# A change to a kernel

A Trainium2 kernel in raw Bass. Each change is traced through the code before it is run; then its result is given, and at the end why.

## The inputs

The reference program's inputs, by name, type and shape:

~~~text
x: float32 [384, 1024]
src: int32 [6528]
dst: int32 [6528]
edge_type_5: int32 [6528]
L0_gnn_edge_type_weights: float32 [4]
L0_gnn_wq: float32 [1024, 1024]
L0_gnn_bq: float32 [1024]
L0_gnn_wk: float32 [1024, 1024]
L0_gnn_bk: float32 [1024]
L0_gnn_wv: float32 [1024, 1024]
L0_gnn_bv: float32 [1024]
L0_gnn_wiq: float32 [1024, 1024]
L0_gnn_biq: float32 [1024]
L0_gnn_wik: float32 [1024, 1024]
L0_gnn_bik: float32 [1024]
L0_gnn_wiv: float32 [1024, 1024]
L0_gnn_biv: float32 [1024]
L0_gnn_wo: float32 [1024, 1024]
L0_gnn_bo: float32 [1024]
L0_ffn_clip_x: float32 [1]
L0_ffn_clip_down: float32 [1]
L0_ffn_w_gate: float32 [352, 1024]
L0_ffn_w_up: float32 [352, 1024]
L0_ffn_w_down: float32 [1024, 352]
~~~

## The kernel

This version passes the check below. Parts that the changes do not touch are left out, as marked.

~~~python
from contextlib import ExitStack
import concourse.bass as bass
from concourse import mybir
F32 = mybir.dt.float32
F32R = mybir.dt.float32r
BF16 = mybir.dt.bfloat16
F16 = mybir.dt.float16
I32 = mybir.dt.int32
ALU = mybir.AluOpType
ACT = mybir.ActivationFunctionType
X_AXIS = mybir.AxisListType.X
AXES = (X_AXIS, mybir.AxisListType.XY)
P = 128
N = 384
NT = N // P
C = 1024
KT = C // P
D = 64
HC = C // 2
E = 6528
EPS = 7
EC = 8 * EPS
ONE_HOT = (7, 6)
I_F = 352
I_TILES = [(0, P), (P, P), (2 * P, I_F - 2 * P)]
# ... lines 26 to 31 stand in the diff
MAGIC = 1.5 * 2.0 ** 23
NO_EDGE = -1e30
QMAX = 127.0
LN_EPS = 1e-5
SCALE = 1.0 / D ** 0.5
BIAS_V, BIAS_Q, BIAS_K, BIAS_IQ, BIAS_IK, BIAS_IV = (KT * i for i in range(6))
CODE_LOW = -108
def gnn_ffn(nc, x, weights, biases, bias_o, edge_cols, edge_rows, edge_w, clips,
            w_gate_up, w_down, key_rows, down_scale_row, out):
    with ExitStack() as ctx:
        def sb(name, shape, dt):
            return ctx.enter_context(nc.sbuf_tensor(name, shape, dt))
        def sem(name):
            return ctx.enter_context(nc.semaphore(name))
        X = sb("X", [P, NT, C], F32)
        XT = [sb(f"XT{i}", [P, KT, N], F32R) for i in range(2)]
        AT = [sb(f"AT{i}", [P, KT, N], F32R) for i in range(2)]
        QT = [sb(f"QT{i}", [P, KT, N], F32R) for i in range(2)]
        V2 = sb("V2", [P, NT, C], F32)
        stage = sb("stage", [P, STAGE, C], F32)
# ... lines 52 to 58 stand in the diff
        guT = sb("guT", [P, KT, 2 * I_F], BF16)
        wdT = sb("wdT", [P, IT, C], BF16)
        ident = sb("ident", [P, P], F32)
        wide = sb("wide", [P, 5 * P], BF16)
        tri = sb("tri", [P, P], BF16)
        iota = sb("iota", [P, N], F16)
        ones = sb("ones", [1, P], F32)
        bias = sb("bias", [P, 6 * KT], F32)
        edges = sb("edges", [P, 3, EC], I32)
# ... lines 68 to 74 left out
        clip = sb("clip", [P, 4, 2], F32)
        stats = sb("stats", [P, NT, 2, 6], F32)
        mv = sb("mv", [P, NT, 2], F32)
        rs = sb("rs", [P, 6, NT], F32)
        smx = sb("smx", [P, 4, 2 * NT], F32)
        wsc = sb("wsc", [P, 3, 2 * IT], F32)
        kinds = sb("kinds", [P, 4], F32)
        dsc = sb("dsc", [P, 4, KT], F32)
        ds_row = key_row[0:KT, :]
# ... lines 84 to 90 stand in the diff
        same = scratch[:, 2 * EPS * P:2 * EPS * P + EPS * P // 2].bitcast(BF16).rearrange("p (e j) -> p e j", e=EPS)
        onehot = scratch[:, 0:EPS * N].bitcast(BF16).rearrange("p (e s n) -> p e s n", e=EPS, s=2)
        gu_in = [V2[:, 0:2, HC:C], scratch[:, 0:C].rearrange("p (b c) -> p b c", b=2), V2[:, 0:2, 0:HC]]
        dn_in = [V2[:, 2, HC:HC + I_F], scratch[:, C:C + I_F], V2[:, 2, 0:I_F]]
        at = 2 * EPS * P + EPS * P // 2
        gu_q = scratch[:, at:at + C // 2].bitcast(BF16).rearrange("p (b c) -> p b c", b=2)
        dn_q = scratch[:, at + C // 2:at + C // 2 + I_F // 2].bitcast(BF16)
        SM = [scratch[:, h * NT * N:(h + 1) * NT * N].rearrange("p (t n) -> p t n", t=NT) for h in range(2)]
        mask = scratch[:, 2 * NT * N:3 * NT * N].rearrange("p (t n) -> p t n", t=NT)
        bo_bc = guT[:, :, :].rearrange("p k i -> p (k i)")[:, 0:2 * C].bitcast(F32)
        at = KT * N // 2
        xqT = scratch[:, 0:at].bitcast(BF16).rearrange("p (k n) -> p k n", k=KT)
        hq = scratch[:, at:at + IT * N // 2].bitcast(BF16).rearrange("p (i n) -> p i n", i=IT)
        at += IT * N // 2
        xq = [area.bitcast(BF16).rearrange("p (t c) -> p t c", t=NT)
              for area in (stage[:, 1, 0:NT * HC // 2], scratch[:, at:at + NT * HC // 2])]
        ds_bc = stage[:, 0, :]
        sig, hid = V2[:, :, 0:N], V2[:, :, HC:HC + N]
# ... lines 109 to 115 stand in the diff
            area, at_c = (QT, (c - RING) * C) if c < 7 else (AT, 0)
            return [area[i][:, :, :].rearrange("p k n -> p (k n)")[:, at_c:at_c + C] for i in range(2)]
        def xq_ps(b):
            return PS[:, 4 + b, :].bitcast(BF16)[:, 0:2 * N].rearrange("p (k n) -> p k n", k=2)
        stage_in = [sem(f"stage_in{i}") for i in range(STAGE)]
        w_high = sem("w_high")
        w_low = sem("w_low")
# ... lines 123 to 134 left out
        t_full = sem("t_full")
        t_high = sem("t_high")
        t_low = sem("t_low")
        proj_high = sem("proj_high")
        proj_low = sem("proj_low")
# ... lines 140 to 145 left out
        oh_used = sem("oh_used")
        diag_ready = sem("diag_ready")
        code_full = sem("code_full")
        ffn_in = [sem(f"ffn_in{i}") for i in range(2)]
# ... lines 150 to 159 stand in the diff
        vp_seen = sem("vp_seen")
        vp_low = sem("vp_low")
        o_full = sem("o_full")
        o_high = sem("o_high")
        o_low = sem("o_low")
# ... lines 165 to 172 left out
        wo_full = sem("wo_full")
# ... lines 174 to 198 left out
            def step(self, ins):
                self.link(ins)
                self.join()
        block = ctx.enter_context(nc.Block())
        @block.sync
        def _(sp):
            def load(c, slot):
                sp.dma_start(stage[:, slot, :], weights[bass.ds(c, 1), :, :].rearrange("c p n -> p (c n)")
                             ).then_inc(stage_in[slot], 16)
            def load_ffn(i, j):
                slot = j % 2
                sp.wait_ge(ffn_q, 4 * i + (j + 1))
                buf = 2 if i == 0 and slot == 1 else slot
                if j < IT:
                    sp.dma_start(gu_in[buf], w_gate_up[bass.ds(IT * i + j, 1), :, :].rearrange(
                        "s p (b n) -> p (s b) n", b=2)
                                 ).then_inc(ffn_in[slot], 16)
                sp.dma_start(dn_in[buf], w_down[bass.ds(4 * i + j, 1), :, :].rearrange("s p n -> p (s n)")
                             ).then_inc(ffn_in[slot], 16)
            for t in (0, 2):
                sp.dma_start(X[:, t, :], x[t * P:(t + 1) * P, :]).then_inc(x_in[t], 16)
            for c in range(STAGE):
                load(c, c)
            def chunks(first, last):
                with sp.Fori(first // 2, last // 2) as i:
                    for j in range(2):
                        sp.wait_ge(w_low, 2 * i + (j - 1))
# ... lines 226 to 230 left out
            def keys_and_chunks(first, last):
                with sp.Fori(first, last) as i:
                    for j in range(2):
# ... lines 234 to 236 left out
                        sp.wait_ge(w_low, 2 * i + (j + 3))
                        load(2 * i + (j + 4), j)
            keys_and_chunks(0, 2)
            sp.wait_ge(t_full, KT)
# ... lines 241 to 244 left out
            for s in range(2, 8):
                sp.wait_ge(w_low, s + 9)
# ... lines 247 to 255 left out
            sp.wait_ge(w_low, CHUNKS - 1)
            sp.dma_start(ds_bc, down_scale_row.rearrange("(a n) -> a n", a=1).to_broadcast([P, C])
                         ).then_inc(dsbc_in, 16)
            for m in range(NT):
                for hf in range(2):
                    cs = slice(hf * HC, (hf + 1) * HC)
                    sp.wait_ge(y_out[hf], m + 1)
                    sp.dma_start(out[m * P:(m + 1) * P, cs], X[:, m, cs]).then_inc(out_done, 16)
            sp.wait_ge(out_done, 16 * 2 * NT)
        @block.gpsimd
        def _(pool):
            pool.memset(ident[:, :], 0.0).then_inc(consts, 1)
# ... lines 268 to 274 left out
            pool.affine_select(out=ident[:, :], in_=ident[:, :], compare_op=ALU.not_equal, fill=1.0,
                               base=0, pattern=[[-1, P]], channel_multiplier=1).then_inc(consts, 1)
            pool.affine_select(out=wide[:, 2 * P:3 * P], in_=wide[:, 2 * P:3 * P], compare_op=ALU.not_equal,
                               fill=1.0, base=0, pattern=[[-1, P]], channel_multiplier=1).then_inc(consts, 1)
            pool.affine_select(out=tri[:, :], in_=tri[:, :], compare_op=ALU.is_ge,
                               fill=0.0, base=-1, pattern=[[1, P]], channel_multiplier=-1).then_inc(consts, 1)
            pool.iota(iota_i, pattern=[[1, N]], base=0, channel_multiplier=0).then_inc(consts, 1)
            pool.iota(code_e[:, :], pattern=[[4, EC]], base=CODE_LOW + 127,
# ... lines 283 to 290 stand in the diff
                    pool.wait_ge(bc_in, 16)
                    pool.wait_ge(y_ready, NT)
                if c >= 2:
                    m, hf = (c - 2) // 2, c % 2
                    cs = slice(hf * HC, (hf + 1) * HC)
                    pool.tensor_tensor(X[:, m, cs], X[:, m, cs], bo_bc[:, cs], ALU.add).then_inc(bo_added, 1)
            with pool.Fori(0, 6) as i:
                for j in range(4):
                    low(4 * i + (CIV + j), j)
            for c in range(CPAIR, CPAIR + 4):
                low(c, c % RING)
            def spare_low(c):
                pool.wait_ge(w_high, c + 1)
# ... lines 304 to 326 stand in the diff
            for c in range(53, CHUNKS):
                spare_low(c)
            for t in range(0, 2 * NT, 2):
                pool.wait_ge(d_scaled, t + 1)
                pool.tensor_tensor(X[:, t // 2, 0:HC], X[:, t // 2, 0:HC], V2[:, t // 2, 0:HC], ALU.add
                                   ).then_inc(y_out[0], 1)
        @block.scalar
        def _(act):
            chain = Chain(act, act_chain)
            act.dma_start(X[:, 1, :], x[P:2 * P, :]).then_inc(x_in[1], 16)
            act.dma_start(edge_row[:, :, :], edge_rows).then_inc(edges_in, 16)
            act.dma_start(edges[:, :, :], edge_cols).then_inc(edges_in, 16)
            act.dma_start(bias[:, :], biases).then_inc(small_in, 16)
# ... lines 340 to 343 left out
            act.dma_start(bo_bc, bias_o.rearrange("(a n) -> a n", a=1).to_broadcast([P, C])).then_inc(bc_in, 16)
            act.wait_ge(consts, 10)
            chain.step(act.activation(rs[:, 4, :], kinds[:, 0:NT], ACT.Sqrt))
            def high(c2, c, slot):
                act.wait_ge(stage_in[slot % STAGE], 16 * (c2 + 1))
                act.wait_ge(w_used, c + 1)
                act.activation(ring[0][:, slot, :], stage[:, slot % STAGE, :], ACT.Copy).then_inc(w_high, 1)
            def spare_high(c):
                act.wait_ge(stage_in[c % STAGE], 16 * (c // 2 + 1))
                act.wait_ge(w_used, RING + (CO if c == CHUNKS - 1 else CO - 1))
                act.activation(wo_chunk(c - CO)[0], stage[:, c % STAGE, :], ACT.Copy).then_inc(w_high, 1)
            def t_take(tau, bank, dst):
                act.wait_ge(t_full, tau + 1)
                act.activation(dst, PS[:, bank, 0:N], ACT.Copy).then_inc(t_high, 1)
# ... lines 358 to 364 left out
            def early(dst, chunk0, bias0):
                with act.Fori(0, 2) as i:
                    for j in range(4):
                        high(2 * i + ((chunk0 + AHEAD + j) // 2), 4 * i + (chunk0 + AHEAD + j), (j + AHEAD) % RING)
                        act.wait_ge(w_used, 4 * i + (RING + chunk0 + j + 1))
                        act.activation(dst[0][:, bass.ds(4 * i + j, 1), :].rearrange("p k n -> p (k n)"),
                                       PS[:, PROJ + j % 2, 0:N], ACT.Identity,
                                       bias=bias[:, bass.ds(4 * i + (bias0 + j), 1)]).then_inc(proj_high, 1)
# ... lines 373 to 375 left out
            with act.Fori(0, 2) as i:
                for j in range(4):
                    high(2 * i + ((CIV + AHEAD + j) // 2), 4 * i + (CIV + AHEAD + j), (j + AHEAD) % RING)
                    if j == 3:
                        act.wait_ge(w_used, 4 * i + (RING + CIV + 4))
# ... lines 381 to 385 left out
                    if j < IT:
                        i0, iw = I_TILES[j]
                        act.activation(guT[:, :, bass.ds(I_F * i + i0, iw)], gu_ps[:, :, 0:iw], ACT.Copy)
                    for t, (_, iw) in enumerate(I_TILES):
                        ins = act.activation(wdT[0:iw, t, bass.ds(4 * P * i + j * P, P)], dn_ps[0:iw, t, :], ACT.Copy)
                    ins.then_inc(ffn_evac, 1)
            chain.step(act.activation(ew[:, 1, :], ew[:, 0, :], ACT.Abs))
            chain.step(act.activation(ew[:, 2, :], ew[:, 1, :], ACT.Exp, scale=-1.0))
            act.activation(ew[:, 3, :], ew[:, 2, :], ACT.Ln, bias=1.0).then_inc(soft_in, 1)
            act.activation(clip[:, 1, :], clip[:, 0, :], ACT.Exp, scale=-1.0).then_inc(soft_in, 1)
            early(QT, CQ, BIAS_Q)
# ... lines 397 to 464 stand in the diff
                act.wait_ge(var_ready, NT + m + 1)
                act.activation(rs[:, 1, m:m + 1], rs[:, 0, m:m + 1], ACT.Sqrt).then_inc(root_ready, 1)
                act.activation(V2[:, m, :], X[:, m, :], ACT.Identity, bias=nmean[:, m:m + 1]).then_inc(centred, 1)
            chain.step(act.activation(rs[:, 4, :], kinds[:, 0:NT], ACT.Sigmoid))
            act.wait_ge(centred, NT)
            act.wait_ge(x_scaled, 1)
            for hf in range(2):
                for m in range(NT):
                    half = V2[:, m, hf * HC:(hf + 1) * HC]
                    act.activation(half, half, ACT.Copy, scale=rs[:, 5, m:m + 1]).then_inc(t_ready, 1)
# ... lines 475 to 478 left out
            for i, (_, iw) in enumerate(I_TILES):
                act.wait_ge(gu_full, i + 1)
                act.activation(sig[0:iw, i, :], PS[0:iw, GATE[i], 0:N], ACT.Sigmoid,
                               scale=wsc[0:iw, 2, i:i + 1]).then_inc(sig_ready, 1)
            act.wait_ge(h_scale, 1)
            for i, (_, iw) in enumerate(I_TILES):
                act.activation(hid[0:iw, i, :], hid[0:iw, i, :], ACT.Copy,
                               scale=gmx[0:iw, 12:13]).then_inc(ht_ready, 1)
            act.wait_ge(dsbc_in, 16)
            act.activation(ds_bc, ds_bc, ACT.Copy, scale=gmx[:, 10:11]).then_inc(ds_scaled, 1)
        @block.tensor
# ... lines 490 to 496 stand in the diff
                for k in range(KT):
                    ins = pe.transpose(PS[:, k, m * P:(m + 1) * P], V2[:, m, k * P:(k + 1) * P], ident[:, :])
                    if m == NT - 1:
                        ins.then_inc(t_full, 1)
            def passes(outs, lhs, rhs, start, stop):
                for n, (a, b) in enumerate(((0, 0), (0, 1), (1, 0))):
                    ins = pe.matmul(outs, lhs[a], rhs[b], start=start and n == 0, stop=stop and n == 2,
                                    skip_group_check=True)
                return ins
            def begin(c, a):
                pe.wait_ge(w_low, c + 1)
                if a is not None:
                    pe.wait_ge(proj_low, a + 1)
            def part(slot, bank, src, ks, after=None, turned=False):
                w = [ring[i][:, slot, :].rearrange("p (k o) -> p k o", k=KT) for i in range(2)]
                for k in ks:
                    if turned:
                        pe.wait_ge(t_low, k + 3)
                    ins = passes(PS[:, PROJ + bank, 0:N], [w[i][:, k, :] for i in range(2)],
                                 [src[i][:, k, :] for i in range(2)], k == 0, k == KT - 1)
                    if after and k < KT - 1:
                        after(k)
                return ins
            def finish(ins):
                ins.then_inc(w_used, 1)
            def project(c, a, slot, src):
                begin(c, a)
                finish(part(slot, slot % 2, src, range(KT)))
            with pe.Fori(0, 2) as i:
                for j in range(4):
                    begin(4 * i + j, 4 * i + j)
                    pe.wait_ge(t_low, j + 3)
# ... lines 529 to 539 left out
            with pe.Fori(0, 2) as i:
                for j in range(4):
                    pe.wait_ge(w_low, 4 * i + (CIV + j + 1))
                    pe.wait_ge(proj_low, 2 * j + 4)
                    w = [ring[s][:, j, :].rearrange("p (k o) -> p k o", k=2) for s in range(2)]
                    for k2 in range(2):
                        k = 2 * j + k2
                        for m in range(NT):
                            if k == 0:
                                pe.wait_ge(acc_free, NT * i + (m + 1))
                                if m == 2:
                                    pe.wait_ge(proj_low, 7 + 2)
# ... lines 552 to 567 left out
            with pe.Fori(0, 2) as i:
                for j in range(4):
                    first = 2 * sum(ONE_HOT) * i + (sum(ONE_HOT) * (j // 2) + ONE_HOT[0] * (j % 2))
# ... lines 571 to 573 left out
                    finish(part(j, j % 2, XT, range(KT), lambda k: edge(first + k, k) if k < ONE_HOT[j % 2] else None))
            for s in range(NT):
                ins = pe.matmul(PS[:, ACC + s, 0:N], wide[:, 0:P], wide[:, 0:N], start=False, stop=True,
                                skip_group_check=True)
            ins.then_inc(code_full, 1)
            with pe.Fori(0, 2) as i:
                for j in range(4):
# ... lines 581 to 694 stand in the diff
            def reduce_max(n):
                row, all_rows = RED[n]
                for i in range(3):
                    pe.wait_ge(red_t, 3 * n + i + 1)
                    ins = pe.transpose(PS[0:1, row, i * P:(i + 1) * P], gmx[:, 4 * n + i:4 * n + i + 1], ident[:, :])
# ... lines 700 to 706 left out
            def turn_ints(k):
# ... lines 708 to 710 left out
                for k2 in range(2):
                    for m in range(NT):
                        cs = slice((k % 2 * 2 + k2) * P, (k % 2 * 2 + k2 + 1) * P)
# ... lines 714 to 733 left out
            for t in range(2 * NT):
                m, hf = t // 2, t % 2
                for i, (_, iw) in enumerate(I_TILES):
                    if t == 0:
                        pe.wait_ge(hq_ready, i + 1)
                    ins = pe.matmul(PS[:, DOWN[t], :], hq[0:iw, i, m * P:(m + 1) * P],
                                    wdT[0:iw, i, hf * HC:(hf + 1) * HC], start=(i == 0), stop=(i == IT - 1))
                ins.then_inc(d_full, 1)
        @block.vector
        def _(dve):
            chain = Chain(dve, dve_chain)
            dve.sem_inc(t_low, 2)
            dve.sem_inc(proj_low, 2)
            dve.sem_inc(acc_free, NT)
# ... lines 748 to 755 stand in the diff
                chain.join()
                chain.step(dve.bn_aggr(mv[:, m, :], stats[:, m, :, :].rearrange("p a b -> p (a b)")))
                dve.tensor_scalar(rs[:, 0, m:m + 1], mv[:, m, 1:2], LN_EPS, None, ALU.add).then_inc(var_ready, 1)
            def norm(n, m):
# ... lines 760 to 762 left out
                chain.step(dve.scalar_tensor_tensor(two, inv, v, root, ALU.mult, ALU.add))
                chain.step(dve.tensor_scalar(two, two, 0.5, None, ALU.mult))
                chain.step(dve.reciprocal(inv, two))
                dve.tensor_scalar(V2[:, m, :], X[:, m, :], mv[:, m, 0:1], inv,
                                  ALU.subtract, ALU.mult).then_inc(y_ready, 1)
# ... lines 768 to 774 left out
            dve.scalar_tensor_tensor(key_row[:, :], edge_row[:, 0, :], float(N), edge_row[:, 1, :],
                                     ALU.mult, ALU.add).then_inc(keys_made, 1)
            def t_rest(tau, bank, high, low):
                dve.wait_ge(t_high, tau + 1)
                dve.tensor_tensor(low, PS[:, bank, 0:N], high.bitcast(F32), ALU.subtract).then_inc(t_low, 1)
# ... lines 780 to 795 left out
            dve.tensor_scalar(diag[:, :], ident[:, :], 1.75 * 2.0 ** (CODE_LOW - 4), None,
                              ALU.mult).then_inc(diag_ready, 1)
            def tile_low(a, k, b, dst, col):
                dve.wait_ge(proj_high, a + 1)
                at_k = [dst[s][:, bass.ds(k, 1), :].rearrange("p k n -> p (k n)") for s in range(2)]
                dve.scalar_tensor_tensor(at_k[1], PS[:, PROJ + b, 0:N], bias[:, bass.ds(col, 1)],
                                         at_k[0].bitcast(F32), ALU.add, ALU.subtract).then_inc(proj_low, 1)
# ... lines 803 to 835 left out
            base = chain.n
# ... lines 837 to 886 left out
            base = chain.n
            with dve.Fori(0, 4) as w:
                chain.n = 2 * w + base
                tile_low(2 * w + 16, 2 * w, 0, AT, 2 * w + BIAS_K)
                chain.step(dve.tensor_scalar(SM[1], kind, kinds[:, bass.ds(w, 1)], ew[:, 5, bass.ds(w, 1)],
                                             ALU.is_equal, ALU.mult))
                tile_low(2 * w + 17, 2 * w + 1, 1, AT, 2 * w + (BIAS_K + 1))
                chain.step(dve.tensor_tensor(mask, mask, SM[1], ALU.add))
            chain.n = base + 8
            dve.wait_ge(ds_turned, 1)
# ... lines 897 to 972 stand in the diff
                row, all_rows = RED[n]
                dve.wait_ge(red_b, 2 * n + 1)
                dve.tensor_reduce(gmx[0:1, 8:9], PS[0:1, row, 0:3 * P], X_AXIS, ALU.max).then_inc(red_m, 1)
                dve.wait_ge(red_b, 2 * n + 2)
                chain.step(dve.tensor_tensor(gmx[:, 9 + n:10 + n], PS[:, all_rows, 0:1], clip[:, 2, n:n + 1], ALU.mult))
            most, least, over, under = (smx[:, c, :] for c in range(4))
            for m in range(NT):
                mean, inv = mv[:, m, 0:1], rs[:, 2, m:m + 1]
                for hf in range(2):
                    t = 2 * m + hf
# ... lines 983 to 989 stand in the diff
                        chain.link(dve.tensor_reduce(least[:, t:t + 1], X[:, m, cs], X_AXIS, ALU.min))
                chain.join()
                chain.step(dve.bn_aggr(mv[:, m, :], stats[:, m, :, :].rearrange("p a b -> p (a b)")))
                dve.tensor_scalar(nmean[:, m:m + 1], mean, -1.0, None, ALU.mult)
                dve.tensor_scalar(rs[:, 0, m:m + 1], mv[:, m, 1:2], LN_EPS, None, ALU.add).then_inc(var_ready, 1)
                if m == NT - 1:
                    chain.step(dve.tensor_reduce(least[:, t:t + 1], X[:, m, cs], X_AXIS, ALU.min))
# ... lines 997 to 1008 left out
                dve.tensor_tensor(gmx[:, m:m + 1], over[:, m:m + 1], inv, ALU.mult).then_inc(red_t, 1)
            greatest(0)
            chain.step(dve.reciprocal(gmx[:, 11:12], gmx[:, 9:10]))
            dve.tensor_scalar(rs[:, 5, :], rs[:, 2, :], gmx[:, 11:12], None, ALU.mult).then_inc(x_scaled, 1)
            dve.tensor_scalar(wsc[:, 2, :], wsc[:, 1, :], gmx[:, 9:10], 2.0, ALU.mult, ALU.mult).then_inc(scales_ready, 1)
# ... lines 1014 to 1016 left out
            for hf in range(2):
                for m in range(NT):
                    dve.wait_ge(t_ready, NT * hf + m + 1)
                    round_off(V2[:, m, hf * HC:(hf + 1) * HC], xq[hf][:, m, :]).then_inc(xq_ready, 1)
# ... lines 1021 to 1040 left out
            for t in range(2 * NT):
                m, cs = t // 2, slice(t % 2 * HC, (t % 2 + 1) * HC)
                dve.wait_ge(d_full, t + 1)
                dve.tensor_tensor(V2[:, m, cs], PS[:, DOWN[t], :], ds_bc[:, cs], ALU.mult).then_inc(d_scaled, 1)
                if t % 2:
                    dve.wait_ge(d_scaled, t + 1)
                    dve.tensor_tensor(X[:, m, cs], X[:, m, cs], V2[:, m, cs], ALU.add).then_inc(y_out[1], 1)
NAMES = ["x", "weights", "biases", "bias_o", "edge_cols", "edge_rows", "edge_w", "clips",
         "w_gate_up", "w_down"]
def layout(x, src, dst, edge_type_5, L0_gnn_edge_type_weights, L0_gnn_wq, L0_gnn_bq, L0_gnn_wk, L0_gnn_bk,
# ... lines 1051 to 1053 left out
    def tiles(w):
# ... lines 1055 to 1090 left out
~~~

## The check

Each version is built for the chip and then run in the instruction-level simulator with its race detector on. The run must end, and the outputs must be finite and agree with the reference within bounds. A version can fail by a data race, a semaphore race, a deadlock, NaN or inf, wrong values, a read of memory that it has not written, or a refusal by the build. The simulator fills memory that was never written with NaN and refuses most reads of bytes that still belong to an earlier tile.

## Change 1, to the kernel above

~~~diff
--- before.py
+++ after.py
@@ -26,6 +26,7 @@
 IT = len(I_TILES)
 RING = 4
 STAGE = 2
+PIECES = [slice(q * C // 4, (q + 1) * C // 4) for q in range(4)]
 CV, CIV, CQ, CK, CPAIR, CO = 0, 8, 16, 24, 32, 48
 CHUNKS = 56
 AHEAD = 2
@@ -52,7 +53,7 @@
         ring = [sb(f"ring{i}", [P, RING, C], F32R) for i in range(2)]
         scratch = sb("scratch", [P, 3 * NT * N], F32)
         PT = [[sb(f"PT{h}{i}", [P, NT, N], F32R) for i in range(2)] for h in range(2)]
-        Q2 = [sb(f"Q2{i}", [P, N], F32R) for i in range(2)]
+        Q2 = [[sb(f"Q2{b}{i}", [P, N], F32R) for i in range(2)] for b in range(2)]
         K2 = [sb(f"K2{i}", [P, N], F32R) for i in range(2)]
         ROWS = [slice(h * D, h * D + D) for h in range(2)]
         VA = [sb(f"VA{h}", [P, NT, P], F32R) for h in range(2)]
@@ -84,7 +85,11 @@
         gmx = sb("gmx", [P, 13], F32)
         nmean = sb("nmean", [P, NT], F32)
         PS = ctx.enter_context(nc.psum_tensor("PS", [P, 8, HC], F32))
-        PROJ, TPOSE, SCORE, OUT = 0, 2, 4, 6
+        PROJ, TPOSE, OUT = 0, 2, 1
+        def score_bank(p, h, m):
+            return 2 + h * NT + m if p < 7 else 2 + (2 * m + h) % 4
+        def turn_bank(p, h, m):
+            return 2 + h * NT + m if p < 7 else 2 + (h * NT + m) % 4
         ACC = 4
         INNER_V = (7, 6, 0)
         key_bc = scratch[:, 0:2 * EPS * P].rearrange("p (b e j) -> p b e j", b=2, e=EPS)
@@ -109,7 +114,7 @@
         iota_i = scratch[:, 3 * C:3 * C + N].bitcast(I32)
         gu_ps = PS[:, 2, :].bitcast(BF16).rearrange("p (k i) -> p k i", k=KT)
         dn_ps = PS[:, 3, :].bitcast(BF16)[:, 0:IT * P].rearrange("p (i o) -> p i o", i=IT)
-        WO, GATE, UP, DOWN, RED = (0, 4, 6), (0, 1, 2), (3, 6, 7), (0, 1, 2, 3, 6, 7), ((2, 3), (4, 5))
+        WO, GATE, UP, DOWN, RED = ((0, 6), (7, 4), (5, 2)), (0, 1, 2), (3, 6, 7), (0, 1, 2, 3, 6, 7), ((1, 3), (4, 5))
         def wo_chunk(c):
             if c < RING:
                 return [ring[i][:, c, :] for i in range(2)]
@@ -150,10 +155,10 @@
         ffn_q = sem("ffn_q")
         ffn_full = sem("ffn_full")
         ffn_evac = sem("ffn_evac")
-        s_full = sem("s_full")
+        s_full = [sem(f"s_full{h}") for h in range(2)]
         s_seen = sem("s_seen")
         s_free = sem("s_free")
-        nb_ready = sem("nb_ready")
+        greatest_in = sem("greatest_in")
         exp_done = sem("exp_done")
         p_ready = sem("p_ready")
         vp_high = sem("vp_high")
@@ -283,8 +288,10 @@
                       channel_multiplier=0).then_inc(consts, 1)
             def low(c, slot):
                 pool.wait_ge(w_high, c + 1)
-                pool.tensor_tensor(ring[1][:, slot, :], stage[:, slot % STAGE, :],
-                                   ring[0][:, slot, :].bitcast(F32), ALU.subtract).then_inc(w_low, 1)
+                for piece in PIECES:
+                    ins = pool.tensor_tensor(ring[1][:, slot, piece], stage[:, slot % STAGE, piece],
+                                             ring[0][:, slot, piece].bitcast(F32), ALU.subtract)
+                ins.then_inc(w_low, 1)
             for c in range(CIV):
                 low(c, c % RING)
                 if c == 2:
@@ -304,23 +311,24 @@
                 high, low_part = wo_chunk(c - CO)
                 pool.tensor_tensor(low_part, stage[:, c % STAGE, :], high.bitcast(F32), ALU.subtract).then_inc(w_low, 1)
             def pair_v(u):
-                pool.wait_ge(o_full, 2 * u + 1)
                 for h, r in enumerate(ROWS):
-                    pool.tensor_copy(VA[h][:, :, r], V2[:, :, bass.ds(u * P + h * D, D)]).then_inc(vp_high, 1)
-                for h, r in enumerate(ROWS):
-                    pool.wait_ge(vp_high, 2 * u + (h + 1))
+                    if u:
+                        pool.wait_ge(o_full, 2 * u + h - 1)
+                    pool.tensor_copy(VA[h][:, :, r], V2[:, :, u * P + h * D:u * P + h * D + D]).then_inc(vp_high, 1)
+                    pool.wait_ge(vp_high, 2 * u + h + 1)
                     pool.sem_inc(vp_seen, 1)
-                    pool.tensor_tensor(VA[h][:, :, ROWS[1 - h]], V2[:, :, bass.ds(u * P + h * D, D)],
+                    pool.tensor_tensor(VA[h][:, :, ROWS[1 - h]], V2[:, :, u * P + h * D:u * P + h * D + D],
                                        VA[h][:, :, r].bitcast(F32), ALU.subtract).then_inc(vp_low, 1)
             pair_v(0)
-            low(36, 0)
-            low(37, 1)
-            with pool.Fori(0, 3) as i:
-                for b in range(2):
-                    low(4 * i + (38 + 2 * b), (2 + 2 * b) % RING)
-                    low(4 * i + (39 + 2 * b), (3 + 2 * b) % RING)
-                    pair_v(2 * i + (b + 1))
+            for c in range(CPAIR + 4, 48):
+                low(c, c % RING)
+                if c % 2 == 0 and c >= 40:
+                    pair_v((c - 38) // 2)
+            low(48, 0)
+            pair_v(5)
+            low(49, 1)
             low(50, 2)
+            pair_v(6)
             low(51, 3)
             spare_low(52)
             pair_v(7)
@@ -397,68 +405,69 @@
             early(AT, CK, BIAS_K)
             def q_high(t):
                 act.wait_ge(w_used, 2 * t + (RING + CPAIR + 1))
-                act.activation(Q2[0][:, :], PS[:, PROJ, 0:N], ACT.Identity,
-                               bias=bias[:, bass.ds(t + BIAS_IQ, 1)]).then_inc(proj_high, 1)
+                act.activation(Q2[t % 2][0][:, :], PS[:, PROJ, 0:N], ACT.Identity,
+                               bias=bias[:, BIAS_IQ + t:BIAS_IQ + t + 1]).then_inc(proj_high, 1)
             def k_high(t):
                 act.wait_ge(w_used, 2 * t + (RING + CPAIR + 2))
-                act.activation(K2[0][:, :], PS[:, PROJ + 1, 0:N], ACT.Identity,
-                               bias=bias[:, bass.ds(t + BIAS_IK, 1)]).then_inc(proj_high, 1)
+                act.activation(K2[0][:, :], PS[:, PROJ + (t < 2), 0:N], ACT.Identity,
+                               bias=bias[:, BIAS_IK + t:BIAS_IK + t + 1]).then_inc(proj_high, 1)
             def exps(p, h):
-                act.wait_ge(nb_ready, 2 * p + (h + 1))
+                act.wait_ge(greatest_in, 2 * p + h + 1)
                 for m in range(NT):
-                    ins = act.activation(SM[h][:, m, :], SM[h][:, m, :], ACT.Exp, scale=SCALE,
-                                         bias=smx[:, 1, h * NT + m:h * NT + m + 1],
+                    ins = act.activation(SM[h][:, m, :], SM[h][:, m, :], ACT.Exp, scale=-1.0,
+                                         bias=smx[:, 0, h * NT + m:h * NT + m + 1],
                                          accum_out=smx[:, 2, h * NT + m:h * NT + m + 1])
                 ins.then_inc(exp_done, 1)
             def o_take(u, h):
                 r = slice(h * D, h * D + D)
-                act.wait_ge(o_full, 2 * u + (h + 2))
-                act.activation(XT[0][r, bass.ds(u, 1), :].rearrange("p k n -> p (k n)"), PS[r, OUT + h, 0:N],
-                               ACT.Identity, bias=bias[r, bass.ds(u + BIAS_IV, 1)]).then_inc(o_high, 1)
-            def probs_high(u, first, last):
-                for n in range(first, last):
-                    t_take(6 * u + (8 + n), TPOSE + n % 2, PT[n // NT][0][:, n % NT, :])
-            high(17, 34, 2)
+                act.wait_ge(o_full, 2 * u + h + 1)
+                act.activation(XT[0][r, u, :], PS[r, OUT, 0:N], ACT.Identity,
+                               bias=bias[r, BIAS_IV + u:BIAS_IV + u + 1]).then_inc(o_high, 1)
+            def probs_high(u, h):
+                for m in range(NT):
+                    t_take(6 * u + (KT + h * NT + m), turn_bank(u, h, m), PT[h][0][:, m, :])
+            def pair_high(c):
+                high(c // 2, c, c % RING)
+            pair_high(34)
             q_high(0)
-            high(17, 35, 3)
+            pair_high(35)
             k_high(0)
-            high(18, 36, 0)
-            exps(0, 0)
+            pair_high(36)
             q_high(1)
-            exps(0, 1)
-            probs_high(0, 0, 2)
-            high(18, 37, 1)
-            def pair(u, half, c, slot):
-                probs_high(u, 2, 4)
-                k_high(u + 1)
-                probs_high(u, 4, 6)
-                high(half, c, slot)
-                o_take(u, 0)
-                high(half, c + 1, slot + 1)
+            for u in range(-1, 5):
+                if u >= 0:
+                    o_take(u, 0)
                 exps(u + 1, 0)
-                q_high(u + 2)
                 exps(u + 1, 1)
-                probs_high(u + 1, 0, 2)
-                o_take(u, 1)
-            with act.Fori(0, 3) as i:
-                for b in range(2):
-                    pair(2 * i + b, 2 * i + (19 + b), 4 * i + (38 + 2 * b), (2 + 2 * b) % RING)
-            high(25, 50, 2)
-            probs_high(6, 2, 4)
+                k_high(u + 2)
+                if u >= 0:
+                    o_take(u, 1)
+                probs_high(u + 1, 0)
+                probs_high(u + 1, 1)
+                pair_high(39 + 2 * u)
+                pair_high(40 + 2 * u)
+                q_high(u + 3)
+            o_take(5, 0)
+            pair_high(49)
+            exps(6, 0)
+            exps(6, 1)
             k_high(7)
-            probs_high(6, 4, 6)
-            high(25, 51, 3)
+            o_take(5, 1)
+            probs_high(6, 0)
+            probs_high(6, 1)
+            pair_high(50)
+            pair_high(51)
             o_take(6, 0)
+            exps(7, 0)
+            exps(7, 1)
             spare_high(52)
-            exps(7, 0)
+            o_take(6, 1)
             spare_high(53)
-            exps(7, 1)
-            probs_high(7, 0, 2)
-            o_take(6, 1)
+            probs_high(7, 0)
+            probs_high(7, 1)
             spare_high(54)
-            probs_high(7, 2, 6)
+            o_take(7, 0)
             spare_high(55)
-            o_take(7, 0)
             o_take(7, 1)
             chain.step(act.activation(rs[:, 4, :], kinds[:, 0:NT], ACT.Sqrt))
             for m in range(NT):
@@ -490,7 +499,6 @@
         def _(pe):
             pe.sem_inc(w_used, RING)
             pe.sem_inc(oh_used, EPS)
-            pe.sem_inc(o_full, 1)
             pe.wait_ge(consts, 10)
             for m in range(NT):
                 pe.wait_ge(y_ready, m + 1)
@@ -581,114 +589,109 @@
                     project(4 * i + (CK + j), 4 * i + (16 + j), j, XT)
             pe.wait_ge(ffn_evac, 8 + 1)
             pe.transpose(PS[0:KT, TPOSE, 0:P], dsc[:, 1, :], ident[:, :]).then_inc(ds_turned, 1)
-            def score(p, m):
-                pe.wait_ge(s_free, 6 * p + (2 * m + 2))
-                for n, (a, b) in enumerate(((0, 0), (0, 1), (1, 0))):
-                    for h, r in enumerate(ROWS):
-                        ins = pe.matmul(PS[:, SCORE + h, 0:N], Q2[a][r, m * P:(m + 1) * P], K2[b][r, :],
-                                        start=n == 0, stop=n == 2)
-                        if n == 2:
-                            ins.then_inc(s_full, 1)
-            def turn_probs(u, h, m):
-                if m == 0:
-                    pe.wait_ge(p_ready, 2 * u + (h + 1))
-                pe.wait_ge(t_low, 6 * u + (8 + 3 * h + m + 1))
-                for n in range(NT):
-                    ins = pe.transpose(PS[:, TPOSE + (h * NT + m) % 2, n * P:(n + 1) * P],
-                                       SM[h][:, n, m * P:(m + 1) * P], ident[:, :])
-                ins.then_inc(t_full, 1)
+            def score(p, tiles):
+                for m in tiles:
+                    for n, (a, b) in enumerate(((0, 0), (0, 1), (1, 0))):
+                        for h, r in enumerate(ROWS):
+                            ins = pe.matmul(PS[:, score_bank(p, h, m), 0:N], Q2[p % 2][a][r, m * P:(m + 1) * P],
+                                            K2[b][r, :], start=n == 0, stop=n == 2)
+                            if n == 2:
+                                ins.then_inc(s_full[h], 1)
+            def turn_probs(u, h):
+                pe.wait_ge(p_ready, 2 * u + h + 1)
+                for m in range(NT):
+                    if u == 7 and (h, m) > (1, 0):
+                        pe.wait_ge(t_low, 2 + KT + 6 * u + m)
+                    for n in range(NT):
+                        ins = pe.transpose(PS[:, turn_bank(u, h, m), n * P:(n + 1) * P],
+                                           SM[h][:, n, m * P:(m + 1) * P], ident[:, :])
+                    ins.then_inc(t_full, 1)
             def weigh(u, h):
-                pe.wait_ge(vp_low, 2 * u + (h + 1))
-                pe.wait_ge(t_low, 6 * u + (8 + 3 * h + 3 + 2))
-                pe.wait_ge(o_low, 2 * u + (h + 1))
+                pe.wait_ge(vp_low, 2 * u + h + 1)
+                if u or h:
+                    pe.wait_ge(o_low, 2 * u + h)
+                pe.wait_ge(t_low, 2 + KT + 6 * u + NT * (h + 1))
                 for m in range(NT):
                     for s in range(2):
-                        ins = pe.matmul(PS[:, OUT + h, 0:N], VA[h][:, m, :], PT[h][s][:, m, :],
+                        ins = pe.matmul(PS[:, OUT, 0:N], VA[h][:, m, :], PT[h][s][:, m, :],
                                         start=(m, s) == (0, 0), stop=(m, s) == (NT - 1, 1))
                 ins.then_inc(o_full, 1)
+            def pair_part(c, ks, bank=0):
+                return part(c % RING, bank, QT if c % 2 == 0 else AT, ks)
+            def pair_project(c, bank=0):
+                finish(pair_part(c, range(KT), bank))
             project(32, 24, 0, QT)
             project(33, 25, 1, AT)
             begin(34, 26)
-            part(2, 0, QT, range(0, 6))
-            pe.wait_ge(proj_low, 26 + 2)
-            score(0, 0)
-            part(2, 0, QT, range(6, 7))
-            score(0, 1)
-            finish(part(2, 0, QT, range(7, 8)))
-            score(0, 2)
-            project(35, 27, 3, AT)
-            turn_probs(0, 0, 0)
-            turn_probs(0, 0, 1)
-            def pair(u, c0, slot0):
-                a0 = 2 * u + 28
-                begin(c0, a0)
-                part(slot0, 0, QT, range(0, 4))
-                turn_probs(u, 0, 2)
-                turn_probs(u, 1, 0)
-                part(slot0, 0, QT, range(4, 6))
-                turn_probs(u, 1, 1)
-                turn_probs(u, 1, 2)
-                finish(part(slot0, 0, QT, range(6, 8)))
-                weigh(u, 0)
-                pe.wait_ge(proj_low, a0 + 2)
-                score(u + 1, 0)
-                begin(c0 + 1, a0 + 1)
-                part(slot0 + 1, 1, AT, range(0, 1))
-                score(u + 1, 1)
-                part(slot0 + 1, 1, AT, range(1, 2))
-                score(u + 1, 2)
-                part(slot0 + 1, 1, AT, range(2, 6))
+            pair_part(34, range(0, 6))
+            pe.wait_ge(proj_low, 2 + 26)
+            score(0, range(NT))
+            finish(pair_part(34, range(6, 8)))
+            begin(35, 27)
+            pair_project(35, 1)
+            turn_probs(0, 0)
+            turn_probs(0, 1)
+            begin(36, 28)
+            pair_project(36)
+            pe.wait_ge(proj_low, 2 + 28)
+            weigh(0, 0)
+            for u in range(5):
+                pe.wait_ge(proj_low, 2 + 2 * u + 28)
+                pe.wait_ge(t_low, 2 + KT + 6 * u + 6)
+                score(u + 1, range(NT))
+                begin(37 + 2 * u, 2 * u + 30)
+                pair_project(37 + 2 * u)
                 weigh(u, 1)
-                finish(part(slot0 + 1, 1, AT, range(6, 8)))
-                turn_probs(u + 1, 0, 0)
-                turn_probs(u + 1, 0, 1)
-            with pe.Fori(0, 3) as i:
-                for b in range(2):
-                    pair(2 * i + b, 4 * i + (36 + 2 * b), 2 * b)
-            def output(m, hf, j):
-                w = [chunk[:, :].rearrange("p (k o) -> p k o", k=2) for chunk in wo_chunk(4 * hf + j)]
-                if m == 0:
-                    pe.wait_ge(w_low, CO + 4 * hf + j + 1)
-                    pe.wait_ge(o_low, 4 * (j + 1) + 2)
-                for k2 in range(2):
-                    k = 2 * j + k2
-                    ins = passes(PS[:, WO[m] + hf, :], [XT[i][:, k, m * P:(m + 1) * P] for i in range(2)],
-                                 [w[i][:, k2, :] for i in range(2)], k == 0, k == KT - 1)
-                if j == 3:
-                    ins.then_inc(wo_full, 1)
-            pe.wait_ge(proj_low, 39 + 2)
-            output(0, 0, 0)
-            turn_probs(6, 0, 2)
-            turn_probs(6, 1, 0)
-            output(0, 0, 1)
-            turn_probs(6, 1, 1)
-            turn_probs(6, 1, 2)
+                turn_probs(u + 1, 0)
+                turn_probs(u + 1, 1)
+                begin(38 + 2 * u, 2 * u + 31)
+                pair_project(38 + 2 * u)
+                weigh(u + 1, 0)
+            def output(m, hf, js):
+                for j in js:
+                    w = [chunk[:, :].rearrange("p (k o) -> p k o", k=2) for chunk in wo_chunk(4 * hf + j)]
+                    if m == 0 or (m, hf) == (1, 0):
+                        pe.wait_ge(w_low, CO + 4 * hf + j + 1)
+                        pe.wait_ge(o_low, 4 * (j + 1))
+                    for k2 in range(2):
+                        k = 2 * j + k2
+                        ins = passes(PS[:, WO[m][hf], :], [XT[i][:, k, m * P:(m + 1) * P] for i in range(2)],
+                                     [w[i][:, k2, :] for i in range(2)], k == 0, k == KT - 1)
+                    if j == 3:
+                        ins.then_inc(wo_full, 1)
+            pe.wait_ge(proj_low, 2 + 38)
+            pe.wait_ge(t_low, 2 + KT + 6 * 6)
+            score(6, range(NT))
+            begin(47, 40)
+            pair_project(47)
+            weigh(5, 1)
+            turn_probs(6, 0)
+            turn_probs(6, 1)
+            pe.wait_ge(proj_low, 2 + 40)
+            output(0, 0, (0, 1))
             weigh(6, 0)
-            pe.wait_ge(proj_low, 40 + 2)
-            score(7, 0)
-            score(7, 1)
-            score(7, 2)
+            pe.wait_ge(t_low, 2 + KT + 6 * 7)
+            score(7, (0, 1))
+            output(0, 0, (2,))
+            pe.wait_ge(s_free, 2)
+            score(7, (2,))
             weigh(6, 1)
-            output(0, 0, 2)
-            output(0, 1, 0)
-            turn_probs(7, 0, 0)
-            turn_probs(7, 0, 1)
-            output(1, 0, 0)
-            turn_probs(7, 0, 2)
-            turn_probs(7, 1, 0)
-            output(0, 1, 1)
-            turn_probs(7, 1, 1)
-            turn_probs(7, 1, 2)
+            output(0, 1, (0, 1))
+            turn_probs(7, 0)
+            output(1, 0, (0,))
+            turn_probs(7, 1)
+            output(1, 0, (1,))
             weigh(7, 0)
-            output(1, 0, 1)
+            output(1, 0, (2,))
+            output(0, 1, (2,))
             weigh(7, 1)
-            output(0, 1, 2)
-            output(0, 0, 3)
-            output(0, 1, 3)
-            for m in range(1, NT):
-                for hf in range(2):
-                    for j in range(2 if (m, hf) == (1, 0) else 0, 4):
-                        output(m, hf, j)
+            output(1, 1, (0, 1, 2))
+            output(0, 0, (3,))
+            output(0, 1, (3,))
+            output(1, 0, (3,))
+            output(1, 1, (3,))
+            output(2, 0, range(4))
+            output(2, 1, range(4))
             def keep_clock(n):
                 for _ in range(n):
                     pe.matmul(PS[:, 0, 0:N], wide[:, 0:P], wide[:, 0:N], start=True, stop=True)
@@ -748,8 +751,6 @@
             dve.sem_inc(key_used, 2)
             dve.sem_inc(ffn_q, 2)
             dve.sem_inc(ffn_evac, 1)
-            dve.sem_inc(s_free, 2)
-            dve.sem_inc(o_low, 2)
             def moments(m):
                 for g in range(2):
                     chain.link(dve.bn_stats(stats[:, m, g, :], X[:, m, g * HC:(g + 1) * HC]))
@@ -897,76 +898,59 @@
             dve.tensor_copy(ds_row[:, :], PS[0:KT, TPOSE, 0:P]).then_inc(ds_made, 1)
             def q_low(t):
                 dve.wait_ge(proj_high, 2 * t + 25)
-                dve.scalar_tensor_tensor(Q2[1][:, :], PS[:, PROJ, 0:N], bias[:, bass.ds(t + BIAS_IQ, 1)],
-                                         Q2[0][:, :].bitcast(F32), ALU.add, ALU.subtract).then_inc(proj_low, 1)
+                dve.scalar_tensor_tensor(Q2[t % 2][1][:, :], PS[:, PROJ, 0:N], bias[:, BIAS_IQ + t:BIAS_IQ + t + 1],
+                                         Q2[t % 2][0][:, :].bitcast(F32), ALU.add, ALU.subtract).then_inc(proj_low, 1)
             def k_low(t):
                 dve.wait_ge(proj_high, 2 * t + 26)
-                dve.scalar_tensor_tensor(K2[1][:, :], PS[:, PROJ + 1, 0:N], bias[:, bass.ds(t + BIAS_IK, 1)],
+                dve.scalar_tensor_tensor(K2[1][:, :], PS[:, PROJ + (t < 2), 0:N], bias[:, BIAS_IK + t:BIAS_IK + t + 1],
                                          K2[0][:, :].bitcast(F32), ALU.add, ALU.subtract).then_inc(proj_low, 1)
-            def masked(p, m):
-                for h in range(2):
-                    dve.wait_ge(s_full, 6 * p + (2 * m + h + 1))
+            def masked(p, h):
+                for m in range(NT):
+                    dve.wait_ge(s_full[h], NT * p + m + 1)
                     dve.sem_inc(s_seen, 1)
-                    dve.tensor_tensor_reduce(SM[h][:, m, :], PS[:, SCORE + h, 0:N], mask[:, m, :], 1.0, -3e38,
-                                             ALU.add, ALU.max, smx[:, 0, h * NT + m:h * NT + m + 1]
-                                             ).then_inc(s_free, 1)
-            def negate(p):
-                dve.wait_ge(s_free, 6 * p + (6 + 2))
-                for h in range(2):
-                    hs = slice(h * NT, (h + 1) * NT)
-                    dve.tensor_scalar(smx[:, 1, hs], smx[:, 0, hs], -SCALE, None, ALU.mult).then_inc(nb_ready, 1)
+                    ins = dve.tensor_tensor_reduce(SM[h][:, m, :], PS[:, score_bank(p, h, m), 0:N], mask[:, m, :],
+                                                   -SCALE, 3e38, ALU.add, ALU.min,
+                                                   smx[:, 0, h * NT + m:h * NT + m + 1])
+                    if (p, m) == (7, 0):
+                        ins.then_inc(s_free, 1)
+                    if m == NT - 1:
+                        ins.then_inc(greatest_in, 1)
             def normalise(p, h):
                 hs = slice(h * NT, (h + 1) * NT)
-                dve.wait_ge(exp_done, 2 * p + (h + 1))
+                dve.wait_ge(exp_done, 2 * p + h + 1)
                 chain.step(dve.reciprocal(smx[:, 3, hs], smx[:, 2, hs]))
                 for m in range(NT):
                     ins = dve.tensor_scalar(SM[h][:, m, :], SM[h][:, m, :], smx[:, 3, h * NT + m:h * NT + m + 1],
                                             None, ALU.mult)
                 ins.then_inc(p_ready, 1)
             def o_rest(u, h):
-                r = slice(h * D, h * D + D)
-                at_u = [XT[s][r, bass.ds(u, 1), :].rearrange("p k n -> p (k n)") for s in range(2)]
-                dve.wait_ge(o_high, 2 * u + (h + 1))
-                chain.step(dve.scalar_tensor_tensor(at_u[1], PS[r, OUT + h, 0:N], bias[r, bass.ds(u + BIAS_IV, 1)],
-                                                    at_u[0].bitcast(F32), ALU.add, ALU.subtract))
-                dve.tensor_tensor(at_u[1], PS[ROWS[1 - h], OUT + h, 0:N], at_u[1].bitcast(F32), ALU.add
+                r = ROWS[h]
+                dve.wait_ge(o_high, 2 * u + h + 1)
+                chain.step(dve.scalar_tensor_tensor(XT[1][r, u, :], PS[r, OUT, 0:N], bias[r, BIAS_IV + u:BIAS_IV + u + 1],
+                                                    XT[0][r, u, :].bitcast(F32), ALU.add, ALU.subtract))
+                dve.tensor_tensor(XT[1][r, u, :], PS[ROWS[1 - h], OUT, 0:N], XT[1][r, u, :].bitcast(F32), ALU.add
                                   ).then_inc(o_low, 1)
+            def probs_low(u, h):
+                for m in range(NT):
+                    t_rest(6 * u + (KT + h * NT + m), turn_bank(u, h, m), PT[h][0][:, m, :], PT[h][1][:, m, :])
             q_low(0)
             k_low(0)
-            masked(0, 0)
-            masked(0, 1)
-            masked(0, 2)
-            negate(0)
-            normalise(0, 0)
             q_low(1)
-            normalise(0, 1)
-            def probs_low(u, first, last):
-                for n in range(first, last):
-                    t_rest(6 * u + (8 + n), TPOSE + n % 2, PT[n // NT][0][:, n % NT, :], PT[n // NT][1][:, n % NT, :])
-            probs_low(0, 0, 2)
-            def pair(u, proj=True):
-                probs_low(u, 2, 4)
-                k_low(u + 1)
-                probs_low(u, 4, 6)
+            for u in range(-1, 7):
                 masked(u + 1, 0)
                 masked(u + 1, 1)
-                masked(u + 1, 2)
-                negate(u + 1)
-                o_rest(u, 0)
+                if u >= 0:
+                    o_rest(u, 0)
                 normalise(u + 1, 0)
-                if proj:
-                    q_low(u + 2)
                 normalise(u + 1, 1)
-                probs_low(u + 1, 0, 2)
-                o_rest(u, 1)
-            base = chain.n
-            with dve.Fori(0, 3) as i:
-                for b in range(2):
-                    chain.n = 8 * i + (base + 4 * b)
-                    pair(2 * i + b)
-            chain.n = base + 24
-            pair(6, False)
-            probs_low(7, 2, 6)
+                if u < 6:
+                    k_low(u + 2)
+                if u >= 0:
+                    o_rest(u, 1)
+                probs_low(u + 1, 0)
+                probs_low(u + 1, 1)
+                if u < 5:
+                    q_low(u + 3)
             o_rest(7, 0)
             o_rest(7, 1)
             def greatest(n):
@@ -983,7 +967,7 @@
                     cs = slice(hf * HC, (hf + 1) * HC)
                     dve.wait_ge(wo_full, t + 1)
                     dve.sem_inc(s_seen, 1)
-                    chain.step(dve.tensor_tensor_reduce(X[:, m, cs], PS[:, WO[m] + hf, :], X[:, m, cs], 1.0, -3e38,
+                    chain.step(dve.tensor_tensor_reduce(X[:, m, cs], PS[:, WO[m][hf], :], X[:, m, cs], 1.0, -3e38,
                                                         ALU.add, ALU.max, most[:, t:t + 1]))
                     chain.link(dve.bn_stats(stats[:, m, hf, :], X[:, m, cs]))
                     if t < 2 * NT - 1:
~~~

### Trace

1. The diff in order.
   - `PIECES` is added. `Q2` becomes two buffers by `t % 2`, 3 KiB more per partition.
   - `SCORE` goes. `score_bank` and `turn_bank` give banks 2..7 for p < 7, and four banks 2..5 for p = 7. `OUT` is bank 1, and `WO` and `RED` are remapped.
   - `s_full` splits per head, `nb_ready` becomes `greatest_in`, and the seeds of `o_full`, `s_free` and `o_low` go.
   - Pool: `low` is issued in four pieces, and `pair_v` is unrolled with per-head waits.
   - ACT: the attention is unrolled; `exps` uses scale -1 and bias `smx[:, 0]`.
   - PE: `score(p, tiles)`, `turn_probs(u, h)`, `weigh`, `output(m, hf, js)` and a new schedule.
   - DVE: `masked(p, h)` is head-major with scale -SCALE and min, `negate` goes, and the order is new.

2. `low` pieces: four slices of 256 columns cover C = 1024, and the increment sits on the last. Each Pool core keeps to its own 16 partitions, so its pieces run in sequence. The Trainium skill (GPSIMD) says an instruction completes when all eight cores have signalled, so the last piece completing puts the earlier ones behind it. Closed.

3. Startup of pairs. `q_low(0)` and `k_low(0)` bring `proj_low` to 2 + 26 = 28, and `score(0)` waits for 28. Bank 2 was last read by the `ds_row` copy, earlier on DVE. Chunk 35 goes to bank 1, read by `k_high(1)` because `PROJ + (t < 2)` is 1 for t = 1. `weigh(0, 0)` writes bank 1 after `proj_low` 30, that is after `k_low(1)`. Order holds.

4. `Q2` and `K2` reuse: `q_high(2)` writes `Q2[0][0]` after `w_used` >= 41, chunk 36, which PE finishes after `score(0)`. `k_high(1)` waits for 40, chunk 35, also after `score(0)`. `k_high(2)` waits for 42, chunk 37, issued after `score(1)`. No overlap.

5. Do transposes and scores collide in banks 2..7? `turn_probs(u, h)` waits `p_ready` 2u+h+1. `normalise(u, 0)` follows both `masked` calls in DVE order, so every score bank has been read. `score(u+1)` waits `t_low` 2+8+6u+6, all six `t_rest` of pair u, and each of these waits for the matching `t_high`. Middle trip u = 2: 28 against a total of 2+8+18 = 28. The counts agree.

6. `PT`, `SM`, `VA`: `probs_high(u+1, ...)` follows `o_take(u, 0)` and `o_take(u, 1)`, so `weigh` has read `PT`. `masked(u+1, h)` waits on scores issued after `turn_probs(u, ...)`. `pair_v(u)` waits `o_full` 2u+h-1, which is exactly `weigh(u-1, h)` with the seed gone. For u = 1 that is 1 and 2. `weigh(u, h)` waits `o_low` 2u+h, so bank 1 was read by the previous `o_rest`.

7. Softmax sign: was `exp(SCALE*x - SCALE*max)`. If the instruction scales the combined value, SM = -SCALE*x and the min is -SCALE*max, so exp(-SM + min) is the same function. The printed lines do not state where the scale applies; nothing contradicts this reading.

8. Do the first pairs progress? ACT at u = 0 takes `o_take(0, 0)`, the exps, `k_high(2)`, `o_take(0, 1)` and the probabilities, then chunks 39 and 40. `weigh(1, 0)` needs `vp_low` 3 from `pair_v(1)`, which follows `low(40)`; `high(40)` needs `w_used` 41 and `turn_probs(1)`, both earlier on PE. At u = 4, `weigh(5, 0)` needs `pair_v(5)` after `low(48)`, and `high(48)` needs `w_used` 49, chunk 44, long finished. No cycle there.

9. The tail up to pair 7: `score(6)` waits `proj_low` 40, given by `k_low(6)` in trip u = 4. Chunk 47 waits 41, given by `q_low(7)`. `weigh(6, 0)` needs `pair_v(6)` after `low(50)`, and `high(50)` follows `probs_high(6, 1)`; both are available. Then PE waits `t_low` 52 and issues `score(7, (0, 1))` into banks 2, 3 and 4, 5. `output(0, 0, (2,))` waits `w_low` 51 and `o_low` 12, both reachable.

10. Next on PE stand `pe.wait_ge(s_free, 2)` and then `score(7, (2,))`, which reuses banks 2 and 3. Who raises `s_free` to 2? The seed `dve.sem_inc(s_free, 2)` is removed. The only increments are in `masked`: `if (p, m) == (7, 0): ins.then_inc(s_free, 1)`, once for h = 0 and once for h = 1. The left-out lines predate the change; the old waits 6p+2m+2 match the old seed and one increment per `masked` tile, so no hidden increment exists in that accounting.

11. DVE at u = 6 runs `masked(7, 0)` and then `masked(7, 1)`. Inside `masked(7, 0)`:
   - m = 0 waits `s_full[0]` >= 22, met by tile 0, and `s_free` becomes 1.
   - m = 1 waits 23, met by tile 1.
   - m = 2 waits `s_full[0]` >= 24. Pairs 0..6 give 21 and tiles 0 and 1 of pair 7 give 23 in total. The 24th comes only from `score(7, (2,))`.

12. That score stands behind `wait_ge(s_free, 2)` on the in-order PE stream. The second increment needs `masked(7, 1)` at m = 0, which stands behind `masked(7, 0)` at m = 2 on DVE. PE holds at `s_free` = 1 and DVE holds at `s_full[0]` = 23. Could another engine raise either? ACT waits in `exps(7, 0)` on `greatest_in` 15, which also needs tile m = 2, and Pool never touches these names. Neither count can move, on any timing.

13. Remaining places, briefly: `turn_bank(7, ...)` cycles banks 2..5 with `t_low` waits from (1, 1) on. `WO` puts its outputs in banks 0, 6, 7, 4, 5, 2. `output(1, 0, ...)` in bank 7 has its weight waits. All of this lies after the stall and cannot be reached.

14. Forecast: the attention of pairs 0..6 runs cleanly by the counts above, and the scale semantics in step 7 would only matter for output values at the end. The cycle in steps 10 to 12 is certain on every schedule and comes before any output leaves, so the version should stop in a deadlock in pair 7.

Verdict before the run: it deadlocks (chance of passing: 3 in 100).

### Result

The version deadlocked.

~~~text
DeadlockException: Deadlock detected!
simulate(): machine quiescent with 31 timeline(s) still parked — deadlock:
  core 0 I-1331: parked on SemWait { wait: SyncWait { sync_type: semaphore, id: 142, ant_name: Some("greatest_in"), wait_mode: sem_ge_imm, wait_value: Some(15), wait_reg: None }, receive_overhead_ns: 8 }
  core 0 I-3018: parked on SemWait { wait: SyncWait { sync_type: semaphore, id: 141, ant_name: Some("s_free"), wait_mode: sem_ge_imm, wait_value: Some(2), wait_reg: None }, receive_overhead_ns: 29 }
[cut]
~~~

## Trying a fix

Steps 10 to 12 found this fault: I-3018 is PE's `s_free` >= 2, and I-1331 is ACT's `greatest_in` >= 15 in `exps(7, 0)`. The other parked timelines are cut. DVE must free both tile-0 banks before waiting for tile 2; dropping PE's wait would expose unread scores.

~~~diff
--- before.py
+++ after.py
@@ -905,6 +905,6 @@
                 dve.scalar_tensor_tensor(K2[1][:, :], PS[:, PROJ + (t < 2), 0:N], bias[:, BIAS_IK + t:BIAS_IK + t + 1],
                                          K2[0][:, :].bitcast(F32), ALU.add, ALU.subtract).then_inc(proj_low, 1)
-            def masked(p, h):
-                for m in range(NT):
+            def masked(p, h, tiles=range(NT)):
+                for m in tiles:
                     dve.wait_ge(s_full[h], NT * p + m + 1)
                     dve.sem_inc(s_seen, 1)
@@ -938,6 +938,7 @@
             q_low(1)
             for u in range(-1, 7):
-                masked(u + 1, 0)
-                masked(u + 1, 1)
+                for tiles in ((0,), (1, 2)) if u == 6 else (range(NT),):
+                    masked(u + 1, 0, tiles)
+                    masked(u + 1, 1, tiles)
                 if u >= 0:
                     o_rest(u, 0)
~~~

Pair 7 now reads tile 0 of both heads first, so `s_free` reaches 2 with only `score(7, (0, 1))` issued, and tile 2 may reuse banks 2 and 3. `greatest_in` still rises once per head, to 15 and 16. Pairs 0 to 6 are unchanged. The tail's `t_low`, `o_low` and `w_low` counts close by hand, but the reduce's scale semantics and left-out code after the outputs remain untested risks. Chance of passing: 76 in 100.

The patched version passed the check.

The run confirms that the reordered reads release PE and that the tail then completes with values within bounds; the patched version was not run on a chip. The patch cures the fault and keeps the change. Head 0's tiles 1 and 2 in pair 7 now stand behind head 1's tile 0. "DVE must free both tile-0 banks" is too strong: PE could issue head 0's tile-2 score at `s_free` >= 1, giving up the interleaved heads there.

## Why change 1 failed

The deciding rule comes from the code: an engine's later instruction stands behind its own unmet wait. Before the change, `masked(p, m)` read both heads of a tile before DVE waited for the next tile, and the seed of `s_free` let the first score go ahead. A chip would hang as well (not run); the Trainium skill's page on debugging hangs names an unsatisfiable set of semaphore waits as a cause.

The trace in hindsight. The forecast was right, and steps 10 to 12 decided it.

Step 13 is false in "All of this lies after the stall": `output(0, 0, (0, 1))` and `output(0, 0, (2,))`, in bank 0, stand before `pe.wait_ge(s_free, 2)`.

Step 14 is false in "the attention of pairs 0..6 runs cleanly": `weigh(6, 1)` comes after `score(7, (2,))`, so head 1 of pair 6 is never weighed in the failing version.

Step 7 rested on a guess about where the scale applies. The patched version keeps those lines and its values are within bounds, which supports that reading in the simulator.

Step 10 leaned in part on left-out lines for its claim of no other increment.

To carry over. When a consumer's loop is reordered, for example from tile-major to head-major, and the producer holds tiles back behind a wait on the consumer's increments, list the consumer's order and check that every increment the wait needs comes before the consumer's first wait on the held-back tile.
